# A change to a kernel

A Trainium2 kernel in Tile. Each change is traced through the code before it is run; then its result is given, and at the end why.

## The inputs

From the reference program:

~~~python
kernel_name = 'mk_seq_postln_d4_jaxref_r8_78e143'
~~~

The reference program's inputs, by name, type and shape:

~~~text
L0_attn_x: float32 [1, 1024, 256]
L0_attn_Wq: float32 [256, 2048]
L0_attn_Wk: float32 [256, 512]
L0_attn_Wv: float32 [256, 512]
L0_attn_Wo: float32 [2048, 256]
L0_attn_lam: float32 [16]
L0_ffn_Wr: float32 [256, 8]
L0_ffn_Wg: float32 [8, 256, 256]
L0_ffn_Wu: float32 [8, 256, 256]
L0_ffn_Wd: float32 [8, 256, 256]
L1_attn_Wq: float32 [256, 2048]
L1_attn_bq: float32 [2048]
L1_attn_Wk: float32 [256, 2048]
L1_attn_bk: float32 [2048]
L1_attn_Wv: float32 [256, 2048]
L1_attn_bv: float32 [2048]
L1_attn_Wo: float32 [2048, 256]
L1_attn_bo: float32 [256]
L1_ffn_w_gate_up: float32 [2048, 256]
L1_ffn_w_proj: float32 [256, 1024]
L2_attn_W_qkv: float32 [768, 256]
L2_attn_W_proj: float32 [256, 256]
L2_ffn_gate_W_packed: int32 [2048, 128]
L2_ffn_gate_scales: float32 [2048, 8]
L2_ffn_up_W_packed: int32 [2048, 128]
L2_ffn_up_scales: float32 [2048, 8]
L2_ffn_down_W_packed: int32 [256, 1024]
L2_ffn_down_scales: float32 [256, 64]
L3_attn_Wq: float32 [2048, 256]
L3_attn_Wk: float32 [512, 256]
L3_attn_Wv: float32 [512, 256]
L3_attn_Wo: float32 [256, 2048]
L3_attn_q_scale: float32 [128]
L3_attn_k_scale: float32 [128]
L3_ffn_router_w: float32 [64, 256]
L3_ffn_gate_up_proj: float32 [64, 128, 256]
L3_ffn_down_proj: float32 [64, 256, 64]
L3_ffn_shared_gate_w: float32 [64, 256]
L3_ffn_shared_up_w: float32 [64, 256]
L3_ffn_shared_down_w: float32 [256, 64]
L3_ffn_shared_expert_gate_w: float32 [1, 256]
~~~

## The kernel

This version passes the check below. Parts that the changes do not touch are left out, as marked.

~~~python
import math
from itertools import chain
from contextlib import ExitStack, contextmanager
import ml_dtypes
import numpy as np
import concourse.bass as bass
import concourse.tile as tile
from concourse import mybir
from concourse._compat import with_exitstack
from concourse.bass_types import dram_disjoint_views
from concourse.masks import make_causal_mask, make_identity
F32 = mybir.dt.float32
# ... lines 13 to 19 left out
P = 128
T = 1024
NT = T // P
D = 256
NC = D // P
HALF = 512
PAD = 64
NEG = -1e30
LN_EPS = 1e-5
E3 = 64
K3 = 8
REGION = T
ROW = D + 2 * K3 + E3
ALWAYS, MOST = 12, 60
class Kit:
    def __init__(self, ctx, tc):
        self.tc, self.nc = tc, tc.nc
        self.count = 0
        sizes = {
            "const": 1, "state": 1, "w": 10, "st": 16,
        }
        self.pools = {
            n: ctx.enter_context(tc.tile_pool(name=n, bufs=b)) for n, b in sizes.items()
        }
        self.later = []
        self.scattering = False
        self.pools["dram"] = ctx.enter_context(
            tc.tile_pool(name="dram", bufs=1, space=bass.MemoryType.DRAM)
        )
        self.constants()
    @contextmanager
    def scope(self, wide=2, **sizes):
        with ExitStack() as ctx:
            for n, b in sizes.items():
                self.pools[n] = ctx.enter_context(
                    self.tc.tile_pool(name=f"{n}_{self.count}", bufs=b, reuse_waits="tile")
# ... lines 56 to 66 left out
    def tile(self, pool, shape, dtype=F32, tag=None, bufs=None):
        self.count += 1
        tag = tag or pool
        return self.pools[pool].tile(
            list(shape), dtype, tag=tag, name=f"{tag}_{self.count}", bufs=bufs
        )
    def wide(self):
        return self.tile("wide", [P, 2 * HALF])
    def bank(self):
        return self.tile("bank", [P, HALF])
    def weights(self, shape, source):
        t = self.tile("w", shape)
        self.nc.sync.dma_start(out=t, in_=source)
        return t
# ... lines 81 to 114 left out
        self.xT = self.tile("state", [P, NC, PAD + T], tag="xT")
# ... lines 116 to 124 left out
    def in_order(self, transfers=False):
        e = mybir.EngineType
        engines = {e.PE, e.Activation, e.DVE, e.Pool}
        return self.tc.manual_schedule(engines=engines | {e.SP} if transfers else engines)
    def xcols(self, c, lo, n):
        return self.xT[:, c, PAD + lo : PAD + lo + n]
    def project(self, out, weight, lo, n):
        for c in range(NC):
            self.nc.tensor.matmul(
                out, lhsT=weight(c), rhs=self.xcols(c, lo, n), start=c == 0, stop=c == NC - 1
            )
    def project_rows(self, out, weight, lo, n=P):
# ... lines 137 to 141 left out
        ps = self.bank()
# ... lines 143 to 149 left out
        ps = ps.rearrange("p (c n) -> p c n", c=NC)
# ... lines 151 to 158 left out
        for half in range(2):
            self.norm_half(half)
    def norm_half(self, half):
        tiles = range(4 * half, 4 * half + 4)
# ... lines 163 to 208 left out
        probs = self.tile("p4", [P, 2 * HALF])
# ... lines 210 to 219 left out
        for lo in range(0, n, HALF):
# ... lines 221 to 232 left out
    def ffn(self, chunks, count, hidden, before=iter(()), lag=LAG):
        nc = self.nc
        acc = [self.wide() for _ in range(NC)]
        held = {}
        def add_up(i, half):
            size, gate, up, down, more = held[i] if half == 0 else held.pop(i)
# ... lines 239 to 261 left out
    def add_ffn(self, acc, half, scale=None):
        nc = self.nc
        yT = [self.tile("p4", [P, HALF]) for _ in range(NC)]
# ... lines 265 to 281 left out
class Pair:
    def __init__(self, k, blocks, on_pe=False):
        self.k, self.blocks, self.on_pe = k, blocks, on_pe
        self.width = 32 * sum(blocks)
        n = min(n for n in k.pt_bufs if n >= sum(blocks))
        self.pt = k.tile("pt", [P, 4, n * 32], tag=f"pt{n}", bufs=k.pt_bufs[n])
    def columns(self, slot):
        lo = 32 * self.blocks[0] if slot else 0
        return slice(lo, lo + 32 * self.blocks[slot])
    def turn(self, probs, slot):
        k, n = self.k, self.blocks[slot] * P
        if slot == 0:
            self.turned = k.tile("turned", [P, k.turned])[:, : 4 * self.width]
        squares = self.turned.rearrange("p (b r) -> p b r", b=4)[:, :, self.columns(slot)]
        k.nc.vector.transpose(
            squares.rearrange("p b (k q) -> p b k q", q=32),
            probs[:, :n].rearrange("p (k i b) -> p b k i", b=4, i=32),
        )
        if slot == 1:
            for a in range(4):
                k.nc.sync.dma_start(
                    out=self.pt[:, a, : self.width],
                    in_=self.turned[a * 32 : a * 32 + 32, :].rearrange("i (b r) -> i b r", b=4),
                )
# ... lines 306 to 308 left out
        for lo in range(0, blocks, 4):
# ... lines 310 to 319 left out
    def values(self, out, value, b, last):
        first = b >= self.blocks[0]
        lo = 32 * self.blocks[0] if first else 0
        rhs = self.pt[:, :, lo + b * 32 : lo + b * 32 + 32]
        if not first:
            rhs = self.pt[:, :, : 64 * self.blocks[0]].rearrange("p a (s r) -> p s a r", s=2)
            rhs = rhs[:, :, :, b * 32 : b * 32 + 32]
        out = out[:, P:] if first else out
        self.k.nc.tensor.matmul(
            out.rearrange("p (a q) -> p a q", q=32) if first
            else out.rearrange("p (s a q) -> p s a q", s=2, q=32),
            lhsT=value, rhs=rhs, start=b == 0, stop=last,
# ... lines 332 to 334 left out
class Pipe:
    lag = 5
    depth = 1
    def __init__(self, k, base, slope, more):
        self.k, self.base, self.slope, self.more = k, base, slope, more
        self.pairs = 0
        self.soon = []
        self.turning = []
        self.first, self.rest, self.queued, self.left = [], [], [], 0.0
# ... lines 344 to 366 stand in the diff
            if pair.on_pe:
                self.turning.append(pair.turn_on_pe(probs, slot))
            else:
                pair.turn(probs, slot)
        for waiting in self.soon, self.queued:
            for q in waiting:
                q[0] -= 1
            while waiting and waiting[0][0] <= 0:
                self.rest.append(waiting.pop(0)[1])
    def turn_on(self):
        measure = next(self.turning[0], None)
        if measure is None:
            self.turning.pop(0)
        return measure or 0.0
    def step(self):
        while self.rest:
            measure = next(self.rest[0], None)
            if measure is not None:
                return measure
            self.rest.pop(0)
    def reach(self, pairs):
        while self.pairs < pairs:
            self.left -= self.step()
    def fill(self, beat=None):
# ... lines 391 to 398 stand in the diff
                self.left -= measure
                since += measure
            if beat and since > BEAT:
                since = 0.0
# ... lines 403 to 412 stand in the diff
    nc = k.nc
    k.near, k.near_first = (k.tile("mask", [P, 2, P], BF16, tag=n) for n in ("near", "near_first"))
    mask = k.tile("mask", [P, P])
    for h in range(2):
        rows = slice(h * 64, h * 64 + 64)
        nc.gpsimd.memset(mask, 0.0)
        for first in range(2):
            sides = ((h * 64 - 1, 1, -1), (PAD - h * 64, -1, 1))
            for base, step, mult in ((-PAD, 1, 0),) if first else sides:
# ... lines 422 to 425 left out
            for b in range(2):
                if first == 0:
                    nc.gpsimd.tensor_copy(k.near[rows, b], mask[rows])
                if first == 0 or b == 0:
                    nc.gpsimd.tensor_copy(k.near_first[rows, b], mask[rows])
    k.same = k.tile("mask", [P, P], BF16, tag="same")
# ... lines 432 to 437 left out
def attn0(k, a):
# ... lines 439 to 464 left out
    def rotated(weight, half, first, second, scale):
        parts = []
# ... lines 467 to 486 left out
    def operands(g, half):
# ... lines 488 to 493 left out
        if heads:
            cols = slice(PAD + half * HALF, PAD + (half + 1) * HALF)
            own = [slice(j * 64, j * 64 + 64) for j in range(2)]
# ... lines 497 to 520 left out
    k.moe_rows = k.tile("dram", [T, D], tag="moe_rows")
# ... lines 522 to 538 left out
        ps = k.bank()[:, :16].rearrange("p (t e) -> p t e", t=2)
# ... lines 540 to 559 left out
        ps = k.bank()
# ... lines 561 to 572 left out
        for _ in operands(*runs[0]):
            pass
        units = [(g, t) for g in range(4) for t in range(NT)]
# ... lines 576 to 648 left out
    by = total.rearrange("p (r f b) -> p r f b", r=2, f=2)
    factor, sums, norm = (st[:, 2 + i, :4].rearrange("p (r b) -> p r b", r=2) for i in range(3))
# ... lines 651 to 667 left out
    norm = st[:, 4, :4]
# ... lines 669 to 679 left out
    for at in range(4):
# ... lines 681 to 715 left out
    gu = k.tile("gu", [P, 8, NC, 512])
    wd = k.tile("wd", [P, 8, NC, D])
    rows = k.moe_rows
    results = k.tile("dram", [blocks * P, D], tag="moe_results")
# ... lines 720 to 729 left out
        return k.tile("route", shape, dtype)
    before, all_ones = (k.tile("route", [P, P], BF16, tag=n, bufs=1) for n in ("before", "ones"))
# ... lines 732 to 736 left out
    count = k.tile("route", [P, P], I32, tag="count", bufs=1)
    nc.gpsimd.iota(count, pattern=[[1, P]], base=0, channel_multiplier=0)
    cols = k.tile("route", [P, P], tag="cols", bufs=1)
    nc.gpsimd.tensor_copy(cols, count)
    part = k.tile("route", [P, 1], I32, tag="part", bufs=1)
    nc.gpsimd.iota(part, pattern=[[1, 1]], base=0, channel_multiplier=1)
    place = k.tile("route", [P, 1], tag="place", bufs=1)
    nc.gpsimd.tensor_copy(place, part)
    mine = k.tile("route", [P, 2, NT, 8], tag="mine", bufs=1)
# ... lines 746 to 765 left out
    sums = [small([P, 16]) for _ in range(4)]
# ... lines 767 to 769 left out
    for i, by in enumerate((1, 2, 4)):
# ... lines 771 to 774 left out
    at = k.tile("route", [P, NT, 8], tag="at", bufs=1)
# ... lines 776 to 782 left out
    slot = small([P, 2 * NT])
    nc.vector.tensor_reduce(slot, mine.rearrange("p k t e -> p (k t) e"), axis=AX.X, op=ALU.add)
    slots = k.tile("const", [P, 2 * NT], I32, tag="slots")
    nc.vector.tensor_copy(slots, slot)
    column, block = small([P, 2 * NT], I32), small([P, 2 * NT], I32)
    nc.vector.tensor_scalar(column, slots, 127, None, ALU.bitwise_and)
    nc.vector.tensor_scalar(block, slots, 7, None, ALU.logical_shift_right)
    is_column = k.tile("route", [P, 2 * NT, P], BF16, tag="is_column", bufs=1)
    is_block = k.tile("route", [P, 2, NT, 2, blocks], BF16, tag="is_block", bufs=1)
    hit = k.tile("route", [P, 2, NT, blocks], tag="hit", bufs=1)
# ... lines 793 to 803 left out
    ps = k.bank()[:, : 2 * blocks].rearrange("p (i b) -> p i b", i=2)
# ... lines 805 to 814 left out
    passed = k.tile("route", [P, blocks, 7], tag="passed", bufs=1)
# ... lines 816 to 821 left out
    experts = k.tile("route", [P, blocks], I32, tag="experts", bufs=1)
# ... lines 823 to 825 left out
    tokens = k.tile("route", [P, blocks], I32, tag="tokens", bufs=1)
# ... lines 827 to 838 left out
        ps = k.bank()[:, :D]
# ... lines 840 to 843 left out
        xTs[b] = k.tile("xT", [P, NC, P])
        nc.vector.tensor_copy(xTs[b], two_transposes(taken_rows.pop(b)))
    def hidden(b):
        e = nc.tensor.value_load(experts[0:1, b : b + 1], min_val=0, max_val=7)
        ps, x = k.bank(), xTs.pop(b)
        for c in range(NC):
            nc.tensor.matmul(
                ps, lhsT=x[:, c, :], rhs=gu[:, bass.ds(e, 1), c, :],
                start=c == 0, stop=c == NC - 1,
            )
        s, h = k.tile("s", [P, D]), k.tile("h", [P, D])
        nc.scalar.activation(s, ps[:, :D], AF.Silu)
        nc.vector.scalar_tensor_tensor(h, s, 7.0, ps[:, D:], ALU.min, ALU.mult)
        hs[b] = e, h
    def turned_hidden(b):
        e, h = hs.pop(b)
        hTs[b] = e, k.tile("hT", [P, NC, P])
# ... lines 861 to 863 left out
        ps = k.bank()[:, :D]
# ... lines 865 to 889 left out
def attn1(k, a):
# ... lines 891 to 918 left out
    for _ in load(0):
# ... lines 920 to 925 left out
        ps = k.bank()[:, :256]
        k.project(ps, lambda c: wq[j // 4][:, c, (j % 4) * P : (j % 4 + 1) * P], g * 256, 256)
        out = queries[g].rearrange("p h (t j) -> p h t j", j=16)[:, :, :, j]
        ps = ps.rearrange("p (h t) -> p h t", h=4)
        nc.scalar.activation(out, ps, AF.Identity, bias=scaled_bq[:, j : j + 1], scale=scale)
# ... lines 931 to 933 left out
        ps, at = k.bank(), 4 * g + h
# ... lines 935 to 941 left out
        ps = k.bank()
# ... lines 943 to 961 left out
        while piece not in done:
# ... lines 963 to 977 left out
    units = [(g, h, half, s) for g in range(4) for h in range(4) for half in range(2) for s in range(4)]
# ... lines 979 to 992 left out
        count = 4 * half + 2 * pair + 2
# ... lines 994 to 1002 left out
        at = 4 * g + h
# ... lines 1004 to 1011 left out
    results, slots, prob = k.moe
# ... lines 1013 to 1024 left out
        at = t % 4
# ... lines 1026 to 1030 left out
    beside, now = ffn2_weights(k, a), [0, 0]
    pipe = Pipe(k, 1.85, 0.36, more)
    with k.in_order(transfers=True):
        for t in range(NT):
            two = k.tile("ot", [P, 2, D])
# ... lines 1036 to 1038 left out
        for t, count in ((0, 0), (2, 3), (4, 4), (6, 5)):
# ... lines 1040 to 1046 left out
        for count, (g, h, half, s) in enumerate(units):
# ... lines 1048 to 1071 left out
        for _ in pipe.drain():
            pass
        for _ in beside:
# ... lines 1075 to 1088 left out
    ps = k.bank()
    nc.tensor.matmul(ps, lhsT=k.blocks, rhs=size, start=True, stop=True)
# ... lines 1091 to 1099 left out
def ffn1_weights(k, a):
    k.ternary = []
    for j in range(2):
        for n in ("gate", "up", "down"):
            k.ternary.append(k.tile("dram", [P, 2, HALF], BF16, tag=f"ternary_{n}{j}"))
            for i in range(2):
                out = k.ternary[-1][:, i, :]
                if n == "down":
                    at = (4 * j + 2 * i) * P
                    rows = a["L1_ffn_w_proj"][at : at + 2 * P, :]
                    rows = rows.rearrange("(n p) h -> p n h", p=P)
                    yield ternary(k, rows, [P, 2, D], out)
                else:
# ... lines 1113 to 1134 stand in the diff
        for c in range(NC):
            for i, part in enumerate(xs):
                nc.tensor.matmul(
                    out, lhsT=weight[:, c, :], rhs=part[:, c, lo : lo + HALF],
                    start=c == i == 0, stop=c == i == 1,
                )
    def add_up(i, half):
        gate, up, down = tiles[i // 4 * 3 : i // 4 * 3 + 3]
        cols = slice(i % 4 * P, (i % 4 + 1) * P)
        down = down.rearrange("p a (b h) -> p (a b) h", b=2)[:, i % 4, :]
        g, u = k.bank(), k.bank()
        project(g, gate[:, :, cols], half * HALF)
        project(u, up[:, :, cols], half * HALF)
        s, h, square = (k.tile("t2", [P, HALF]) for _ in range(3))
        nc.scalar.activation(s, g, AF.Silu)
        nc.vector.tensor_tensor(h, s, u, ALU.mult)
        parts = [k.tile("t2", [P, HALF], F32R) for _ in range(2)]
        k.split2(h, *parts)
        total = squares[:, half * HALF : (half + 1) * HALF]
        if i == 0:
            nc.gpsimd.tensor_tensor(total, h, h, ALU.mult)
# ... lines 1156 to 1161 stand in the diff
                    acc[m][:, half * HALF : (half + 1) * HALF],
                    lhsT=down[:, m * P : (m + 1) * P], rhs=part,
                    start=i == n == 0, stop=i == 7 and n == 1,
                )
    def finish(half):
        ps = k.bank()[:, :4]
        for i in range(4):
            at = (4 * half + i) * P
            nc.tensor.matmul(
                ps[:, i : i + 1], lhsT=squares[:, at : at + P], rhs=k.ones, start=True, stop=True
            )
        norm = k.rsqrt(ps, 4, float(np.finfo(np.float32).eps), 1.0 / 1024)
        k.add_ffn(acc, half, norm)
    for i in range(8 + k.LAG):
# ... lines 1176 to 1179 left out
        if i == 7:
            finish(0)
    finish(1)
def attn2(k, a):
    nc = k.nc
    wq, wk, wv = (
        k.weights([P, NC, D], a[n].rearrange("(c p) f -> p c f", p=P))
# ... lines 1187 to 1223 left out
    found, ready = {}, set()
    projected, parts, placed, whole = {}, {}, {}, set()
    def project(*what):
        n, c, half = what
        projected[what] = k.bank()
        k.project(
            projected[what], lambda i: (wq, wk)[n][:, i, c * P : (c + 1) * P], half * HALF, HALF
        )
    def split_high(*what):
        parts[what] = [k.tile("parts", [P, HALF], F32R) for _ in range(2)]
# ... lines 1234 to 1246 left out
        ps = placed[n, ch, half] = k.wide().rearrange("p (i n) -> p i n", i=2)
# ... lines 1248 to 1275 left out
                to = k.tile("dram", [P, 4, HALF], tag=f"rows_{n}{c}")
# ... lines 1277 to 1282 left out
        for _ in range(3):
# ... lines 1284 to 1310 left out
        assert (ch, half) in ready
# ... lines 1312 to 1342 left out
        ps = k.wide()[:, :HALF]
        for s in range(4):
            nc.tensor.transpose(ps[:, s * P : (s + 1) * P], top[:, s, :], k.ident)
        high = k.tile("parts", [P, HALF], F32R, tag="high", bufs=1)
        tall = k.tile("parts", [P, HALF], F32R, tag="tall", bufs=2)
        nc.scalar.activation(high, ps, AF.Copy, scale=sides)
# ... lines 1349 to 1358 left out
        before = None
# ... lines 1360 to 1392 left out
        sums = k.tile("ot", [P, HALF])
# ... lines 1394 to 1400 left out
        for _ in range(4):
# ... lines 1402 to 1408 left out
        for _ in range(4):
            yield
        ps = k.wide()[:, :HALF]
        nc.tensor.matmul(ps, lhsT=pick, rhs=sums, start=True, stop=True)
# ... lines 1413 to 1423 left out
        for _ in range(2):
# ... lines 1425 to 1441 left out
        sums, inv = k.tile("ot", [P, HALF]), k.tile("ot", [P, HALF])
        outs.append(sums)
        nc.scalar.copy(sums, out)
        ps = k.bank()
        nc.tensor.matmul(ps, lhsT=pick, rhs=sums, start=True, stop=True)
# ... lines 1447 to 1455 left out
    with k.in_order():
        units = [(ch, half) for half in range(2) for ch in range(4)]
# ... lines 1458 to 1475 left out
        for _ in range(2):
# ... lines 1477 to 1494 left out
        beside = in_turn(second_half(), value_rows(1))
        for _ in range(3):
# ... lines 1497 to 1499 left out
        for ch, half in units:
# ... lines 1501 to 1518 left out
def ffn2_weights(k, a):
    nc = k.nc
    k.dequantized = []
    work = [(j, n) for j in range(4) for n in ("gate", "up", "down")]
# ... lines 1523 to 1550 left out
    for at, (j, n) in enumerate(work):
        after = work[at + 1] if at + 1 < len(work) else None
        k.dequantized.append(k.tile("dram", [P, 2, HALF], tag=f"decoded_{n}{j}"))
# ... lines 1554 to 1578 left out
                scales = load_scales(*after)
            yield
def ffn2(k, a):
# ... lines 1582 to 1588 stand in the diff
            down = down.rearrange("p i (n h) -> p i n h", n=2)
            for n in range(2):
                for i in range(2):
                    units = slice(n * 256 + i, (n + 1) * 256, 2)
                    yield (
                        P, lambda c, w=gate, s=units: w[:, c, s],
                        lambda c, w=up, s=units: w[:, c, s], down[:, i, n, :], None,
                    )
    def hidden(g, u, half, more):
        t, h = (k.tile("t2", [P, HALF]) for _ in range(2))
        nc.scalar.activation(t, g, AF.Square)
        nc.vector.tensor_scalar(t, t, 0.044715, 1.0, ALU.mult, ALU.add)
        nc.vector.tensor_tensor(t, g, t, ALU.mult)
        nc.scalar.activation(t, t, AF.Tanh, scale=0.7978845608028654)
        nc.vector.scalar_tensor_tensor(h, t, 1.0, g, ALU.add, ALU.mult)
        nc.vector.scalar_tensor_tensor(h, h, 0.5, u, ALU.mult, ALU.mult)
        return h
    k.ffn(chunks(), 16, hidden)
def attn3(k, a):
# ... lines 1608 to 1627 left out
    for _ in load(0):
# ... lines 1629 to 1632 left out
    before, all_ones = (
        book[:, n : n + 64].bitcast(BF16) for n in (202, 266)
    )
    k.book, k.base, k.gate = book, base, book[:, 330:338]
# ... lines 1637 to 1643 left out
    def close(t, n, rstd=None):
        at = t % 4
# ... lines 1646 to 1648 left out
        work = k.tile("w", [P, 2 * HALF])
# ... lines 1650 to 1664 left out
        ps = k.bank()[:, : NC * n * P].rearrange("p (c n) -> p c n", c=NC)
# ... lines 1666 to 1684 left out
        low, total, inv, gate = (st[:, i, :] for i in range(4))
# ... lines 1686 to 1794 left out
    def make_factors(g, half):
        sums, ps = added.pop((g, half)), k.bank()
# ... lines 1797 to 1829 left out
    def more():
# ... lines 1831 to 1874 left out
    with k.in_order(transfers=True):
        for at, (g, b) in enumerate(turns):
# ... lines 1877 to 1887 left out
            if True:
                ensure(make_factors, g, b // 4)
                for h in range(4):
                    if h % 2 == 0:
                        pipe.reach(at * 2 + h // 2 - 4)
                        pair = Pair(k, (b + 1, b + 1), on_pe=(g, h) == (3, 2))
                    pipe.unit(
# ... lines 1895 to 1907 left out
            close_on()
        k.drained = True
        while k.closing or sending:
# ... lines 1911 to 1919 stand in the diff
            for half in range(2):
                self.k.nc.tensor.matmul(
                    ps[64 * half : 64 * half + 64, :],
                    lhsT=self.gate_up[:, c, 64 * j : 64 * j + 64],
                    rhs=self.k.xcols(c, half * HALF, HALF), start=c == 0, stop=c == NC - 1,
                )
# ... lines 1926 to 1949 stand in the diff
    def small(shape, dtype=F32):
        return k.tile("route", shape, dtype)
    sums = [small([P, 32 + E3]) for _ in range(2)]
    for t in sums:
        nc.vector.memset(t[:, :32], 0.0)
    many, number, count = small([P, E3], I32), small([P, E3]), small([P, E3])
    nc.vector.tensor_scalar(many, k.base, -98.0, None, ALU.add)
    nc.vector.scalar_tensor_tensor(count, ids, -float(REGION), many, ALU.mult, ALU.add)
    nc.vector.tensor_scalar(many, count, 0.0, None, ALU.max)
    nc.vector.tensor_scalar(many, many, 5, None, ALU.logical_shift_right)
    nc.vector.tensor_copy(number, many)
    nc.vector.tensor_copy(sums[0][:, 32:], number)
    for i, by in enumerate((1, 2, 4, 8, 16, 32)):
        a, b = sums[i % 2], sums[1 - i % 2]
        nc.vector.tensor_tensor(b[:, 32:], a[:, 32:], a[:, 32 - by : 32 + E3 - by], ALU.add)
    ends = sums[0][:, 32:]
    shape = [P, 2, E3]
    passed = k.tile("route", shape, tag="passed", bufs=1)
    columns = k.tile("two", [P, 2])
# ... lines 1969 to 1990 left out
    where = k.tile("route", [1, 64, 8], I32, tag="where", bufs=1)
# ... lines 1992 to 2003 left out
    keys = k.tile("route", [P, 64], tag="keys", bufs=1)
    nc.vector.tensor_copy(keys, ps)
    longest = k.tile("route", [1, 1], I32, tag="longest", bufs=1)
    nc.vector.tensor_copy(longest, ends[:1, E3 - 1 :])
    odd, sides = small([P, 64], I32), k.tile("route", [P, 64, 2], tag="sides", bufs=1)
    nc.vector.tensor_copy(odd, keys)
    nc.vector.tensor_scalar(odd, odd, 1, None, ALU.bitwise_and)
    nc.vector.tensor_copy(sides[:, :, 1], odd)
    nc.vector.tensor_scalar(sides[:, :, 0], sides[:, :, 1], 0.0, None, ALU.is_equal)
# ... lines 2013 to 2022 stand in the diff
    gu = k.tile("gu", [P, 32, 2, NC, P])
    wd = k.tile("wd", [P, 32, D])
    def weights_for(lo):
        for n in (lo, lo + 2):
            nc.sync.dma_start(
                out=gu[:, n : n + 2].rearrange("p e h c n -> p (e h c n)"),
                in_=a["L3_ffn_gate_up"][:, n * 512 : (n + 2) * 512],
            )
        nc.sync.dma_start(
# ... lines 2032 to 2040 stand in the diff
    def load(group):
        kind, g = group
        xr = rows[group] = k.tile("xr", [P, 4, ROW])
        if kind == "own":
            step = 4 if g else 2
            for lo in range(0, 4, step):
                at = 4 * g + lo
                nc.sync.dma_start(
# ... lines 2049 to 2056 stand in the diff
            _, at = nc.values_load_multi_w_load_instructions(
                where[:, q, :4], engines=[mybir.EngineType.SP], min_val=0,
                max_val=E3 * REGION - 32,
                skip_runtime_bounds_check_because="they are clamped where they are made",
            )
            for j in range(4):
                nc.sync.dma_start(
                    out=xr[32 * j : 32 * j + 32, i, :], in_=k.table[bass.ds(at[j], 32), :]
                )
    def fetch(unit):
        (kind, g), i = unit
        if kind == "own":
            return
        q = 2 * g + i
        first, second = few[q] = [k.tile("w", [P, 4, D]) for _ in range(2)]
        ids_of = {}
        for e in (mybir.EngineType.DVE, mybir.EngineType.Activation):
            _, ids_of[e] = nc.values_load_multi_w_load_instructions(
                where[:, q, 4:], engines=[e], min_val=0, max_val=E3 - 1,
                skip_runtime_bounds_check_because="they are clamped where they are made",
            )
        for j, e in enumerate(ids_of[mybir.EngineType.DVE]):
            nc.vector.tensor_copy(
                first[:, j, :],
                gu.rearrange("p g h c n -> p (g h) (c n)")[:, bass.ds(e, 1), :].rearrange(
# ... lines 2082 to 2089 left out
    def find(group):
        kind, g = group
        n = 4 if kind == "own" else 2
        xr = rows[group][:, :n, :]
        here = slice(n * g, n * g + n)
        mine = ids[:, here] if kind == "own" else keys[:, here]
        waste = (spare if kind == "own" else spare[:, E3:])[:, here]
        eq = k.tile("sel", [P, n, K3])
        at, off, index = (k.tile("sel", [P, n]) for _ in range(3))
        index = index.bitcast(I32)
        nc.vector.tensor_tensor(
            eq, xr[:, :, D : D + K3].bitcast(I32),
            mine.unsqueeze(2).to_broadcast([P, n, K3]), ALU.is_equal,
        )
        nc.vector.tensor_tensor(eq, xr[:, :, D + K3 : D + 2 * K3], eq, ALU.mult)
        nc.vector.tensor_reduce(at, eq, axis=AX.X, op=ALU.add)
        nc.vector.scalar_tensor_tensor(off, at, 0.0, waste, ALU.is_equal, ALU.mult)
        nc.vector.scalar_tensor_tensor(index, at, -1.0, off, ALU.add, ALU.add)
        combs = xr[:, :, D + 2 * K3 :]
        if kind == "own":
            scales = [combs[:, i, n * g + i : n * g + i + 1] for i in range(n)]
        else:
            shape = [P, n, E3]
            picked, scale = k.tile("picked", shape), k.tile("sel", [P, n])
            nc.vector.tensor_tensor(
                picked, ids.unsqueeze(1).to_broadcast(shape),
                mine.unsqueeze(2).to_broadcast(shape), ALU.is_equal,
            )
            nc.vector.tensor_tensor(picked, picked, combs, ALU.mult)
            nc.vector.tensor_reduce(scale, picked, axis=AX.X, op=ALU.add)
            scales = [scale[:, i : i + 1] for i in range(n)]
        found[group] = index, scales
    def turn(unit):
        (kind, g), i = unit
        n = 2 if kind == "own" else 1
        xr = rows[kind, g][:, n * i : n * i + n, :]
        ps = k.bank()[:, : NC * n * P].rearrange("p (c h n) -> p c h n", c=NC, h=n)
        for c in range(NC):
            for h in range(n):
                nc.tensor.transpose(ps[:, c, h, :], xr[:, h, c * P : (c + 1) * P], k.ident)
        xTs[unit] = k.tile("xT", [P, NC, 2, P])
        nc.vector.tensor_copy(xTs[unit][:, :, :n, :], ps)
    def hidden(unit):
        (kind, g), i = unit
        xT, ps = xTs.pop(unit), k.bank()
        if kind == "own":
            for way in range(2):
                for c in range(NC):
                    for e in range(2):
                        nc.tensor.matmul(
                            ps[64 * e : 64 * e + 64, way * P : (way + 1) * P],
                            lhsT=gu[:, 2 * g + i, e, c, 64 * way : 64 * way + 64],
                            rhs=xT[:, c, e, :], start=c == 0, stop=c == NC - 1,
                        )
            s = k.tile("s", [P, P])
            hs[unit] = k.tile("hT", [P, P])
            nc.scalar.activation(s, ps[:, :P], AF.Silu)
            nc.vector.tensor_tensor(hs[unit], s, ps[:, P : 2 * P], ALU.mult)
            return
        h = hs[unit] = k.tile("h", [P, 2, 64])
        ps = ps[:, :P]
        for c in range(NC):
            for j in range(4):
                part = slice(32 * j, 32 * j + 32)
                nc.tensor.matmul(
                    ps[part, :], lhsT=xT[:, c, 0, part],
                    rhs=few[2 * g + i][0][:, j, c * P : (c + 1) * P],
                    start=c == 0, stop=c == NC - 1,
                )
        s = k.tile("s", [P, 2, 64])[:, 0, :]
        nc.scalar.activation(s, ps[:, :64], AF.Silu)
        for r in range(2):
            nc.vector.scalar_tensor_tensor(
                h[:, r, :], s, sides[:, 2 * g + i, r : r + 1], ps[:, 64:], ALU.mult, ALU.mult
            )
    def turn_hidden(unit):
# ... lines 2166 to 2169 left out
        hs[unit] = k.tile("hT", [P, P])
        nc.scalar.copy(hs[unit], ps)
    def down(unit):
        (kind, g), i = unit
        hT, ys, yt = hs.pop(unit), k.wide(), k.tile("y", [P, 2, D])
        index, scales = found[kind, g]
        halves = [slice(64 * h, 64 * h + 64) for h in range(2)]
        ys = ys.rearrange("p (r n) -> p r n", r=2)
        if kind == "own":
            for h, half in enumerate(halves):
                nc.tensor.matmul(
                    ys[:, h, :D], lhsT=hT[half, :], rhs=wd[half, 2 * g + i, :],
                    start=True, stop=True,
                )
            for h in range(2):
                at = 2 * i + h
                nc.scalar.activation(
                    yt[:, h, :], ys[:, h, :D], AF.Copy, scale=scales[at]
# ... lines 2188 to 2190 left out
        for j in range(4):
            part = slice(32 * j, 32 * j + 32)
            nc.tensor.matmul(
                ys[part, 0, :D], lhsT=hT[:, part], rhs=few[2 * g + i][1][:, j, :],
                start=True, stop=True,
            )
# ... lines 2197 to 2211 stand in the diff
            if at + 2 < len(units):
# ... lines 2213 to 2223 stand in the diff
                    turn_hidden(unit)
# ... lines 2225 to 2239 stand in the diff
            run([("more", g) for g in range(ALWAYS // 2, MOST // 2)])
def add_results(k, a):
    nc = k.nc
    rs, ys, stats, roots = {}, {}, {}, {}
    def load(t, lo=0, n=K3):
        if lo == 0:
# ... lines 2246 to 2256 stand in the diff
        for n in range(K3 + 1):
            nc.tensor.matmul(
                y, lhsT=k.ident, rhs=rs[t][:, n - 1, :] if n else k.x[:, t, :], start=n == 0,
                stop=n == K3,
            )
    def measure(t):
        six, two = k.tile("st", [P, 6]), k.tile("st", [P, 2])
        nc.vector.bn_stats(six, ys[t])
        nc.vector.bn_aggr(two, six)
        root = k.tile("st", [P, 1])
        nc.scalar.activation(root, two[:, 1:], AF.Sqrt, bias=k.eps[LN_EPS])
        stats[t], roots[t] = two, root
    def finish(t):
        root, shift, z = roots[t], k.tile("st", [P, 1]), k.tile("z", [P, D])
        nc.vector.reciprocal(root, root)
        nc.vector.scalar_tensor_tensor(shift, stats[t][:, :1], -1.0, root, ALU.mult, ALU.mult)
        nc.scalar.activation(z, ys[t], AF.Identity, bias=shift, scale=root)
        nc.sync.dma_start(out=k.out[t * P : (t + 1) * P, :], in_=z)
    with k.in_order(transfers=True):
        for t in range(NT - 1):
# ... lines 2277 to 2315 stand in the diff
def four_layers(ctx: ExitStack, tc: tile.TileContext, a, out):
    k = Kit(ctx, tc)
    k.out = out
    nc = tc.nc
    nc.sync.dma_start(out=k.x, in_=a["L0_attn_x"].rearrange("(t p) d -> p t d", p=P))
    for stage in STAGES:
        with k.scope(**SCOPES[stage]):
            mine = {ffn0: (), attn1: (), ffn1: (), ffn2: (), attn2: (0, 2), attn3: (0, 2), ffn3: (), add_results: ()}
# ... lines 2324 to 2335 left out
def laid_out(inputs):
# ... lines 2337 to 2362 left out
    gate_up = a.pop("L3_ffn_gate_up_proj").reshape(32, 2, 2, 64, NC, P)
    a["L3_ffn_gate_up"] = gate_up.transpose(5, 0, 1, 4, 2, 3).reshape(P, 64 * D)
    lane = np.arange(P, dtype=np.float32)[:, None]
    experts = np.arange(E3, dtype=np.float32)[None, :]
# ... lines 2367 to 2374 left out
    down = a.pop("L3_ffn_down_proj").transpose(0, 2, 1)
# ... lines 2376 to 2395 left out
~~~

## The check

Each version is built for the chip and then run in the instruction-level simulator with its race detector on. The run must end, and the outputs must be finite and agree with the reference within bounds. A version can fail by a data race, a semaphore race, a deadlock, NaN or inf, wrong values, a read of memory that it has not written, or a refusal by the build. The simulator fills memory that was never written with NaN and refuses most reads of bytes that still belong to an earlier tile. Tile gives a tile its slot at its first write; tiles of one tag take their slots in the order in which the code first writes them, while other ready work may be reordered; a deadlock over slots is found when the kernel is built.

## Change 1, to the kernel above

~~~diff
--- before.py
+++ after.py
@@ -344,23 +344,26 @@
     def then(self, steps):
         self.queued.append([self.lag, steps])
     def unit(self, query, key, blocks, pair, slot, scale=None, masked=False):
-        k = self.k
-        before = self.norm()
+        k, ready = self.k, len(self.first) >= self.depth
+        self.turn_all()
+        if self.depth == 1:
+            self.norm()
+        before = self.first.pop(0) if ready else None
         sc = k.scores(query, key, blocks * P, masked)
         probs, inv = k.exp_scores(sc, blocks * P, scale, masked)
+        self.norm()
         self.first.append([(probs, blocks * P, inv), pair, slot, False])
         self.turn(before)
         self.left = max(self.left, -self.base) + self.base + (self.slope - P * COLUMN) * blocks
-    def norm(self):
+    def turn_all(self):
         while self.turning:
             self.left -= self.turn_on()
-        full = len(self.first) >= self.depth
-        for at, unit in enumerate(self.first):
-            if not unit[3] and (at == 0 and full or unit[1].on_pe):
+    def norm(self):
+        for unit in self.first:
+            if not unit[3]:
                 self.k.norm_probs(*unit[0])
                 unit[3] = True
         self.k.catch_up()
-        return self.first.pop(0) if full else None
     def turn(self, before):
         if before:
             (probs, _, _), pair, slot, _ = before
@@ -391,8 +394,7 @@
         since = 0.0
         while self.left > 0:
             measure = self.step() or self.more()
-            while self.turning:
-                self.left -= self.turn_on()
+            self.turn_all()
             if measure is None:
                 self.left = 0.0
             else:
@@ -403,10 +405,9 @@
                 beat()
     def drain(self):
         while self.first or self.queued or self.rest or self.soon:
-            self.depth = min(self.depth, len(self.first)) or 1
-            self.turn(self.norm() if self.first else None)
-            while self.turning:
-                self.turn_on()
+            self.norm()
+            self.turn(self.first.pop(0) if self.first else None)
+            self.turn_all()
             while self.step():
                 yield
 def window_masks(k):
@@ -1113,22 +1114,28 @@
                     at = (j + (2 if n == "up" else 0)) * 512
                     rows = a["L1_ffn_w_gate_up"][i * P : (i + 1) * P, at : at + 512]
                     yield ternary(k, rows, [P, 512], out)
-def clear_rows(k, experts):
+def clear_rows(k):
+    k.results = k.tile("dram", [NT * P * K3 + (E3 + MOST) * P, D], tag="results")
     k.table = k.tile("dram", [E3 * REGION, ROW], tag="table")
     k.places = dram_disjoint_views(k.table, NT * K3)
-    zero = k.tile("zero", [P, REGION // P * ROW])
-    k.nc.gpsimd.memset(zero, 0.0)
-    for e in experts:
+    k.uncleared = list(range(E3))
+def clear_more(k, zero, count):
+    for e in k.uncleared[:count]:
         rows = k.table[e * REGION : (e + 1) * REGION, :]
         k.nc.gpsimd.dma_start(
             out=rows.rearrange("(p r) w -> p (r w)", p=P), in_=zero
         )
+    del k.uncleared[:count]
 def ffn1(k, a):
     nc = k.nc
     tiles = [k.reload(t, F32R) for t in k.ternary]
     xs = [k.tile("parts", [P, NC, T], F32R) for _ in range(2)]
     for t in range(0, NT, 2):
         k.transpose_two(t, parts=xs)
+    clear_rows(k)
+    zero = k.tile("zero", [P, REGION // P * ROW])
+    nc.gpsimd.memset(zero, 0.0)
+    nc.gpsimd.dma_start(out=k.results[-P:, :], in_=zero[:, :D])
     squares = k.tile("p4", [P, T])
     acc = [k.wide() for _ in range(NC)]
     def project(out, weight, lo):
@@ -1156,6 +1163,7 @@
         else:
             nc.scalar.activation(square, h, AF.Square)
             nc.gpsimd.tensor_tensor(total, total, square, ALU.add)
+            clear_more(k, zero, 1)
         for m in range(NC):
             for n, part in enumerate(parts):
                 nc.tensor.matmul(
@@ -1582,7 +1590,9 @@
     nc = k.nc
     for t in (4, 6):
         k.transpose_two(t, split=True)
-    clear_rows(k, range(E3))
+    zero = k.tile("zero", [P, REGION // P * ROW])
+    nc.gpsimd.memset(zero, 0.0)
+    clear_more(k, zero, E3)
     def chunks():
         for j in range(4):
             gate, up, down = (k.reload(t) for t in k.dequantized[3 * j : 3 * j + 3])
@@ -1911,9 +1921,9 @@
             close_on()
         k.scattering = False
 class Shared:
-    def __init__(self, k, gate_up, down):
-        self.k, self.gate_up, self.down = k, gate_up, down
-        self.h = k.tile("shared", [P, HALF])
+    def __init__(self, k, work):
+        self.k, self.down, self.h = k, work[:, D : 2 * D], work[:, HALF:]
+        self.gate_up = work[:, :D].rearrange("p (c f) -> p c f", c=NC)
     def project(self, j):
         ps = self.k.bank()
         for c in range(NC):
@@ -1926,24 +1936,26 @@
         return ps
     def gate(self):
         self.k.nc.scalar.activation(self.h, self.project(0), AF.Silu)
-    def up(self):
-        self.k.nc.vector.tensor_tensor(self.h, self.h, self.project(1), ALU.mult)
-    def add(self):
-        k = self.k
-        for t in range(4):
-            ys = k.wide()
-            for half in range(2):
+    def rest(self):
+        k, ps, ys = self.k, self.project(1), {}
+        yield
+        k.nc.vector.tensor_tensor(self.h, self.h, ps, ALU.mult)
+        for t in range(5):
+            yield
+            if t < 4:
+                ys[t] = k.wide()
+            for half in range(2 if t < 4 else 0):
                 rows = slice(64 * half, 64 * half + 64)
                 k.nc.tensor.matmul(
-                    ys[:, half * HALF : half * HALF + D],
+                    ys[t][:, half * HALF : half * HALF + D],
                     lhsT=self.h[rows, t * P : (t + 1) * P], rhs=self.down[rows, :],
                     start=True, stop=True,
                 )
-            for half in range(2):
-                at = 4 * half + t
+            for half in range(2 if t else 0):
+                at = 4 * half + t - 1
                 k.nc.vector.scalar_tensor_tensor(
-                    k.x[:, at, :], ys[:, half * HALF : half * HALF + D], k.gate[:, at : at + 1],
-                    k.x[:, at, :], ALU.mult, ALU.add,
+                    k.x[:, at, :], ys[t - 1][:, half * HALF : half * HALF + D],
+                    k.gate[:, at : at + 1], k.x[:, at, :], ALU.mult, ALU.add,
                 )
 def more_blocks(k, ids, column):
     nc = k.nc
@@ -2013,10 +2025,15 @@
     return where, keys, sides, longest
 def ffn3(k, a):
     nc = k.nc
-    shared = k.weights([P, NC, P], a["L3_ffn_shared_gate_up"].rearrange("(c p) f -> p c f", p=P))
-    shared_down = k.tile("w", [P, D])
+    shared = k.tile("w", [P, 2 * HALF])
+    nc.sync.dma_start(
+        out=shared[:, :D].rearrange("p (c f) -> p c f", c=NC),
+        in_=a["L3_ffn_shared_gate_up"].rearrange("(c p) f -> p c f", p=P),
+    )
     for half in range(2):
-        nc.sync.dma_start(out=shared_down[64 * half : 64 * half + 64, :], in_=a["L3_ffn_shared_down"])
+        nc.sync.dma_start(
+            out=shared[64 * half : 64 * half + 64, D : 2 * D], in_=a["L3_ffn_shared_down"]
+        )
     table = k.tile("route", [P, E3 + 1 + E3 + MOST], tag="table", bufs=1)
     nc.sync.dma_start(out=table, in_=a["L3_ffn_table"])
     ids, column, spare = table[:, :E3], table[:, E3 : E3 + 1], table[:, E3 + 1 :]
@@ -2032,9 +2049,9 @@
             out=wd[:, lo : lo + 4],
             in_=a["L3_ffn_down"][lo * P : (lo + 4) * P, :].rearrange("(e p) n -> p e n", p=P),
         )
-    for lo in range(0, 24, 4):
+    for lo in range(0, 16, 4):
         weights_for(lo)
-    results = k.results = k.tile("dram", [NT * P * K3 + (E3 + MOST) * P, D], tag="results")
+    results = k.results
     views = dram_disjoint_views(results, E3 + MOST)
     regions = k.table.rearrange("(e r) w -> e r w", r=REGION)
     rows, few, xTs, hs, found = {}, {}, {}, {}, {}
@@ -2049,8 +2066,8 @@
                     out=xr[:, lo : lo + step, :],
                     in_=regions[at : at + step, :P, :].rearrange("e p w -> p e w"),
                 )
-            if g in (1, 3):
-                weights_for(22 + 2 * g)
+            if 1 < g < 6:
+                weights_for(8 + 4 * g)
             return
         for i in range(2):
             q = 2 * g + i
@@ -2197,15 +2214,13 @@
         nc.scalar.activation(yt[:, 0, :], ys[:, 0, :D], AF.Copy, scale=scales[i])
         k.scatter(views, index[:, i : i + 1], yt[:, 0, :])
     AHEAD = 2
-    def run(groups):
+    def run(groups, beside=iter(())):
         units = [(group, i) for group in groups for i in range(2)]
         for group in groups[:AHEAD]:
             load(group)
         for unit in units[:2]:
             fetch(unit)
         turn(units[0])
-        hidden(units[0])
-        find(units[0][0])
         for at in range(len(units) + 2):
             if at % 2 == 0 and at // 2 + AHEAD < len(groups):
                 load(groups[at // 2 + AHEAD])
@@ -2213,11 +2228,12 @@
                 fetch(units[at + 2])
             if at + 1 < len(units):
                 turn(units[at + 1])
-            if 0 < at < len(units):
+            if at < len(units):
                 if at % 2 == 0:
                     find(units[at][0])
                 hidden(units[at])
-            for unit in units[at - 1 : at] if at else ():
+            own = [unit for unit in units[:1] if unit[0][0] == "own"]
+            for unit in own if at == 0 else [unit for unit in units[at - 1 : at] if unit not in own]:
                 if unit[0][0] == "own":
                     down(unit)
                 else:
@@ -2225,15 +2241,15 @@
             for unit in units[at - 2 : at - 1] if at > 1 else ():
                 if unit[0][0] != "own":
                     down(unit)
+            if len(units) - at < 12:
+                next(beside, None)
     with k.in_order(transfers=True):
-        shared = Shared(k, shared, shared_down)
+        shared = Shared(k, shared)
         where, keys, sides, longest = more_blocks(k, ids, column)
         shared.gate()
         own = [((g + 0.5) / 16, ("own", g)) for g in range(16)]
         more = [((9 * (g + 0.5) / (ALWAYS // 2) + 7) / 16, ("more", g)) for g in range(ALWAYS // 2)]
-        run([group for _, group in sorted(own + more)])
-        shared.up()
-        shared.add()
+        run([group for _, group in sorted(own + more)], shared.rest())
     many = nc.values_load(longest, min_val=0, max_val=4 * MOST)
     with k.tc.If(many > 4 * ALWAYS):
         with k.in_order(transfers=True):
@@ -2246,11 +2262,11 @@
             rs[t] = k.tile("r", [P, K3, D])
         source = k.results[t * P * K3 : (t + 1) * P * K3, :].rearrange("(p r) d -> p r d", r=K3)
         nc.sync.dma_start(out=rs[t][:, lo : lo + n, :], in_=source[:, lo : lo + n, :])
-    def sums(t, e):
+    def sums(t):
         r, y = rs[t], k.x[:, t, :]
         for n in (4, 2, 1):
-            e.tensor_tensor(r[:, :n, :], r[:, :n, :], r[:, n : 2 * n, :], ALU.add)
-        e.tensor_tensor(y, r[:, 0, :], y, ALU.add)
+            nc.vector.tensor_tensor(r[:, :n, :], r[:, :n, :], r[:, n : 2 * n, :], ALU.add)
+        nc.vector.tensor_tensor(y, r[:, 0, :], y, ALU.add)
         ys[t] = y
     def sums_on_pe(t):
         y = ys[t] = k.bank()[:, :D]
@@ -2277,39 +2293,27 @@
             load(t)
         for lo, n in ((0, 4), (4, 2), (6, 2)):
             load(NT - 1, lo, n)
-        for t in (1, 4, 7):
+        for t in (1, 3, 5, 7):
             sums_on_pe(t)
-        for t in (2, 5):
-            sums(t, nc.gpsimd)
-        sums(0, nc.vector)
-        measure(0)
-        measure(1)
-        finish(0)
-        sums(3, nc.vector)
-        finish(1)
-        measure(2)
-        measure(3)
-        finish(2)
-        finish(3)
-        measure(4)
-        sums(6, nc.vector)
-        finish(4)
-        measure(6)
-        measure(5)
-        finish(6)
-        measure(7)
-        finish(5)
-        finish(7)
+        last = None
+        for t in (0, 2, 1, 4, 3, 6, 5, 7):
+            if t % 2 == 0:
+                sums(t)
+            measure(t)
+            if last is not None:
+                finish(last)
+            last = t
+        finish(last)
 STAGES = (attn0, ffn0, attn1, ffn1, attn2, ffn2, attn3, ffn3, add_results)
 SCOPES = {
     attn0: dict(wide=2, mask=1, rope=1, k=6, v=16, q=4, t=4, e=3, diff=4, turned=2, pt=3, ot=3),
     ffn0: dict(wide=0, gu=1, wd=1, route=8, rows=6, xT=3, s=3, h=3, hT=3, y=4, prep=1),
     attn1: dict(q=2, k=5, v=11, pt=2, p4=2, turned=2, ot=7, bv=1, prep=1),
-    ffn1: dict(p4=4, t2=15, parts=2),
+    ffn1: dict(p4=4, t2=15, parts=2, zero=1),
     attn2: dict(wide=3, q=4, k=4, v=2, pt=3, ot=6, tops=2, parts=6),
     ffn2: dict(p4=3, t2=8, zero=1),
     attn3: dict(q=12, k=4, v=8, pt=2, p4=4, turned=2, ot=3, t2=4),
-    ffn3: dict(gu=1, wd=1, route=6, two=5, shared=1, xr=4, xT=2, sel=12, picked=1, s=2, h=2, hT=3, y=5),
+    ffn3: dict(gu=1, wd=1, route=6, two=5, xr=4, xT=2, sel=12, picked=1, s=2, h=2, hT=3, y=5),
     add_results: dict(r=8, z=8),
 }
 @with_exitstack
~~~

### Trace

1. Inventory, in diff order.
 - `Pipe.unit`, `norm`, `turn_all`, `fill`, `drain`: move when `norm_probs`, `catch_up` and the PE turns are issued. They touch probs (p4), inv (st) and `first`.
 - `clear_rows`/`clear_more`: DRAM tiles `table` and `results` are made in ffn1. Clears are split between ffn1 and ffn2, and the `zero` pool is added to ffn1.
 - `Shared`: one "w" tile [P,1024] replaces two "w" tiles and the `shared` pool. `rest()` is a generator holding a bank and wide tiles across yields.
 - ffn3: initial `weights_for` reaches 16 slots, with the rest at own g=2..5.
 - `run`: the first hidden moves into the loop, the first own `down` moves to at=0, and `beside` is stepped near the end.
 - `add_results`: odd t sum on PE, even t on VectorE, in a new order.

2. Could a unit be turned before it is normalised? With depth 1, `turn_all` runs, `self.norm()` normalises the one waiting unit, and the unit is popped. After `exp_scores`, `first` is empty, so the second `norm` only calls `catch_up`. With depth 2, unit 0 is appended flagged False. Unit 1 finds len 1 < 2, pops nothing, and its later `norm` normalises unit 0. Unit 2 pops unit 0 (already normalised), then normalises unit 1. Unit n pops n-2, normalised during n-1. Every popped unit is normalised before `self.turn(before)`.

3. Does `drain` lose a unit? With [n-1, n], `norm` covers both, one is popped and turned, `turn_all` empties `turning`, and the steps are yielded. The next trip takes n. When `first` is empty, `turn(None)` skips its branch and still ages `soon` and `queued`. The loop condition keeps all four lists. Probs tiles live no longer than before, since the pop to `turn` spans the same `exp_scores`. The body of `catch_up` is left out; the extra call only issues deferred work earlier. Nothing printed breaks.

4. Are all table regions cleared before the scatters? `k.uncleared` starts as 0..63. `add_up` calls `clear_more(k, zero, 1)` for i = 1..7 on two halves, which makes 14 regions. `del k.uncleared[:count]` drops each, and ffn2's `clear_more(k, zero, E3)` takes the remaining 50. The zero tile is [P, 8*336], 2688 fp32; a region is 1024*336 elements, viewed as 128 by 2688. Shapes agree. Each stage writes its own `zero` by memset before the first DMA, and both scopes now carry `zero=1`. `clear_rows` comes ahead of the first `add_up`.

5. Does `results` suffer from its early write? `k.results[-P:, :]` receives `zero[:, :D]`, [128,256] on both sides. The tile has 8192 + 124*128 rows, and add_results reads only the first 8192, so those zeroes sit in the waste area. ffn3 takes `results = k.results`, bound since ffn1. The views over it come from a helper whose body is not printed. The clear is a tracked GpSimd DMA two layers earlier, the same kind of write that `k.places` follows for `table`, where views likewise overlie cleared rows. No missing wait is printed.

6. Does ffn1 have the room? The growth is 10,752 bytes per partition. Listed: p4 4*4096, t2 15*2048, parts 2*8192, w 10*4096, which is about 102 KiB before state and const. ffn3's gu alone is 64 KiB and wd 32 KiB, beside the same w. The Trainium skill's SBUF page gives about 208 KiB usable, so ffn1 is far off; its remaining lines are not printed.

7. Is the combined `Shared` tile written before use? Columns 0..255 come from one DMA, 256..511 from two DMAs for partitions 0-63 and 64-127, and 512..1023 from the Silu in `gate`. `gate_up` is [P,2,128], `down` [P,256], `h` [P,512]. The matmuls take `h[rows]` and `down[rows]` on equal partitions, 0 or 64. The in-place multiply has one PSUM input. One "w" slot stays live to the end where two did, so `fetch` has more slots.

8. Does `rest` finish? The calls come when `len(units) - at < 12`, with at to len+1. Units number (16+6)*2 = 44; at runs 33..45, which is 13 calls. The generator yields 1+5 times and needs 7. For t=1, `at` is 0 and 4, reading ys[0]; for t=4, 3 and 7, reading ys[3]. All eight x tiles are updated.

9. Could the held PSUM tiles deadlock? `project(1)`'s bank waits one step for its multiply; meanwhile `turn` and `hidden` each take a bank with a reader issued at once. The bank count is in left-out lines; only two at a time need be live. For wide=2, ys[t-1] is live when ys[t] is first written. A `down` between them, where there is one, takes the other slot, and its ScalarE readers are issued before ys[t]. The peak is two. VectorE's read of ys[t-1] does not depend on ys[t], so even if PE has to wait for that slot no cycle forms.

10. Does `run` keep order? At at=0, turn(units[1]) follows turn(units[0]), so two xT tiles are live of two. `find` and `hidden(units[0])` follow, then `down` for that own unit, whose `hs` and `found` exist. At at=1 the `not in own` test skips it, so `hs.pop` happens once. A run beginning with "more" has an empty `own` list, and units[0] gets `turn_hidden` at at=1 as before.

11. Is any expert weight read before its load? Initial lo 0,4,8,12 covers slots 0..15. g=2..5 gives 16,20,24,28, completing 32. Own g=8 is the first own group to read slot 16. The first "more" group has key 7.75/16, after own 7 at 7.5/16, so it is group 8, fetched at at=14. Own 5 is loaded at at=6. All writes precede any dynamic read in program order.

12. Does `add_results` stall or misread? Odd t on PE hold four banks until their finishes. Should fewer exist, PE's t=7 would wait for finish(1), reached without it. Even t write `k.x[:, t]`, odd t read other columns. r has 8 slots for 8 tiles. The order 0,2,1,4,3,6,5,7 measures and finishes each t once.

13. Forecast: no fault follows from the printed lines. The riskiest new access is ys[t] taking the second wide slot while ys[t-1] is unread. It is closed by the readers of any `down` between them being issued earlier and by the VectorE read not depending on ys[t]. Residual doubt lies in the unseen `catch_up` and the early `results` write under the views. A pass is expected.

Verdict before the run: it passes the check (chance of passing: 84 in 100).

### Result

The version passed the check. It also gave the right result on a Trainium2 chip.

## Why change 1 passed

A near version deadlocked:

~~~text
DeadlockException: Deadlock detected!
Tile w_3991_16676 (needed by I-16619, BassTileConditionalBlock from kernel.py::2243) is waiting for a slot of tag 'w' of pool 'w' (bufs=10); only 3 of that tag's slots are held (by w_2583_10659, w_3485_14320, w_3486_14322), but this control-flow block can't start until as many are free as its body uses.
If the tiles on a line above must be live at the same time, raise bufs= for their tag or give some of them another tag.
  line 2388, in kernel: with tile.TileContext(nc) as tc:
~~~

From that version to this one (the hunks that bear on the fault; 4 others are left out):

~~~diff
--- before.py
+++ after.py
@@ -1920,7 +1922,7 @@
         k.scattering = False
 class Shared:
-    def __init__(self, k, gate_up, down):
-        self.k, self.gate_up, self.down = k, gate_up, down
-        self.h = k.tile("shared", [P, HALF])
+    def __init__(self, k, work):
+        self.k, self.down, self.h = k, work[:, D : 2 * D], work[:, HALF:]
+        self.gate_up = work[:, :D].rearrange("p (c f) -> p c f", c=NC)
     def project(self, j):
         ps = self.k.bank()
@@ -1935,22 +1937,24 @@
     def gate(self):
         self.k.nc.scalar.activation(self.h, self.project(0), AF.Silu)
-    def up(self):
-        self.k.nc.vector.tensor_tensor(self.h, self.h, self.project(1), ALU.mult)
-    def add(self):
-        k = self.k
-        for t in range(4):
-            ys = k.wide()
-            for half in range(2):
+    def rest(self):
+        k, ps, ys = self.k, self.project(1), {}
+        yield
+        k.nc.vector.tensor_tensor(self.h, self.h, ps, ALU.mult)
+        for t in range(5):
+            yield
+            if t < 4:
+                ys[t] = k.wide()
+            for half in range(2 if t < 4 else 0):
                 rows = slice(64 * half, 64 * half + 64)
                 k.nc.tensor.matmul(
-                    ys[:, half * HALF : half * HALF + D],
+                    ys[t][:, half * HALF : half * HALF + D],
                     lhsT=self.h[rows, t * P : (t + 1) * P], rhs=self.down[rows, :],
                     start=True, stop=True,
                 )
-            for half in range(2):
-                at = 4 * half + t
+            for half in range(2 if t else 0):
+                at = 4 * half + t - 1
                 k.nc.vector.scalar_tensor_tensor(
-                    k.x[:, at, :], ys[:, half * HALF : half * HALF + D], k.gate[:, at : at + 1],
-                    k.x[:, at, :], ALU.mult, ALU.add,
+                    k.x[:, at, :], ys[t - 1][:, half * HALF : half * HALF + D],
+                    k.gate[:, at : at + 1], k.x[:, at, :], ALU.mult, ALU.add,
                 )
 def more_blocks(k, ids, column):
@@ -2022,8 +2026,13 @@
 def ffn3(k, a):
     nc = k.nc
-    shared = k.weights([P, NC, P], a["L3_ffn_shared_gate_up"].rearrange("(c p) f -> p c f", p=P))
-    shared_down = k.tile("w", [P, D])
+    shared = k.tile("w", [P, 2 * HALF])
+    nc.sync.dma_start(
+        out=shared[:, :D].rearrange("p (c f) -> p c f", c=NC),
+        in_=a["L3_ffn_shared_gate_up"].rearrange("(c p) f -> p c f", p=P),
+    )
     for half in range(2):
-        nc.sync.dma_start(out=shared_down[64 * half : 64 * half + 64, :], in_=a["L3_ffn_shared_down"])
+        nc.sync.dma_start(
+            out=shared[64 * half : 64 * half + 64, D : 2 * D], in_=a["L3_ffn_shared_down"]
+        )
     table = k.tile("route", [P, E3 + 1 + E3 + MOST], tag="table", bufs=1)
     nc.sync.dma_start(out=table, in_=a["L3_ffn_table"])
@@ -2206,5 +2215,5 @@
         k.scatter(views, index[:, i : i + 1], yt[:, 0, :])
     AHEAD = 2
-    def run(groups):
+    def run(groups, beside=iter(())):
         units = [(group, i) for group in groups for i in range(2)]
         for group in groups[:AHEAD]:
@@ -2233,18 +2242,17 @@
                 if unit[0][0] != "own":
                     down(unit)
+            if len(units) - at < 12:
+                next(beside, None)
     with k.in_order(transfers=True):
-        shared = Shared(k, shared, shared_down)
+        shared = Shared(k, shared)
         where, keys, sides, longest = more_blocks(k, ids, column)
         shared.gate()
         own = [((g + 0.5) / 16, ("own", g)) for g in range(16)]
         more = [((9 * (g + 0.5) / (ALWAYS // 2) + 7) / 16, ("more", g)) for g in range(ALWAYS // 2)]
-        run([group for _, group in sorted(own + more)])
+        run([group for _, group in sorted(own + more)], shared.rest())
     many = nc.values_load(longest, min_val=0, max_val=4 * MOST)
     with k.tc.If(many > 4 * ALWAYS):
         with k.in_order(transfers=True):
             run([("more", g) for g in range(ALWAYS // 2, MOST // 2)])
-    with k.in_order(transfers=True):
-        shared.up()
-        shared.add()
 def add_results(k, a):
     nc = k.nc
~~~

The place most easily broken is the conditional block `with k.tc.If(many > 4 * ALWAYS):`. The rule comes from the message: such a block "can't start until as many are free as its body uses". Its body calls `run` on "more" groups, whose `fetch` takes two "w" tiles per unit.

The near version put `shared.up()` and `shared.add()` after the block. Its separate gate-up and down tiles, likely `w_3485` and `w_3486`, were therefore held across it. With the older `w_2583`, 3 of 10 slots were held and 7 were free, which the message shows was too few. The last readers of the two shared tiles came after the block, so the wait could not end.

This version packs the shared data into one "w" tile and, more decisively, finishes with it earlier: `run([group for _, group in sorted(own + more)], shared.rest())` stands before the If. The guard `if len(units) - at < 12:` gives 13 calls (at 33 to 45 of 44 units), and `rest` needs 7. The last read of the shared tile, by the matmuls of `t=3`, is in the sixth call, at at=38; the seventh, at at=39, reads only `ys[3]`, `k.gate` and `k.x`.

The kernel before the change was protected the same way: `shared.up()` and `shared.add()` preceded the If.

The trace in hindsight. Step 8 decided the case without naming why it matters: 13 calls against 7 needed means the shared tile's last reader is issued before the If. Step 7 counted "w" slots only for `fetch` and never asked what the conditional block must find free; step 9 looked for deadlock only in PSUM. The main risk was thus closed by a count made for another purpose.

Steps 3, 5 and 9 leaned on left-out lines: `catch_up`, the `dram_disjoint_views` helper and the bank count. The pass settles, for this version, the doubts about `catch_up` and the early `results` write in the simulator; the separate chip run gave the right result too.

To carry over. When a change moves work around a Tile `If`, count the slots of each tag that tiles with readers after the block still hold, and compare what is left with what the block's body uses.
